# A change to a kernel

A Trainium2 kernel in raw Bass. Each change is traced through the code before it is run; then its result is given, and at the end why.

## The inputs

From the reference program:

~~~python
kernel_name = 'mk_adaln_d2_jaxref_r8_0ae4ef'
~~~

The reference program's inputs, by name, type and shape:

~~~text
L0_attn_x: float32 [4, 1024, 128]
L0_attn_Wxproj: float32 [96, 128]
L0_attn_Wdt: float32 [1, 64]
L0_attn_bdt: float32 [1]
L0_attn_Wxs: float32 [16, 128]
L0_attn_A_log: float32 [1, 16]
L0_attn_Wout: float32 [128, 16]
L0_attn_Dp: float32 [128]
L0_ffn_Wg: float32 [16, 128]
L0_ffn_W1: float32 [16, 128, 128]
L0_ffn_b1: float32 [16, 128]
L0_ffn_W2: float32 [16, 128, 128]
L0_ffn_b2: float32 [16, 128]
L0_ffn_W3: float32 [16, 128, 128]
L0_ffn_b3: float32 [16, 128]
L0_c: float32 [4, 128]
L0_wmod: float32 [128, 768]
L1_attn_Wq: float32 [128, 128]
L1_attn_Wk: float32 [128, 128]
L1_attn_Wv: float32 [128, 128]
L1_attn_Wo: float32 [128, 128]
L1_attn_rel_emb: float32 [32, 16]
L1_ffn_ln1_w: float32 [128]
L1_ffn_ln1_b: float32 [128]
L1_ffn_q_w: float32 [128, 128]
L1_ffn_q_b: float32 [128]
L1_ffn_k_w: float32 [128, 128]
L1_ffn_k_b: float32 [128]
L1_ffn_v_w: float32 [128, 128]
L1_ffn_v_b: float32 [128]
L1_ffn_o_w: float32 [128, 128]
L1_ffn_o_b: float32 [128]
L1_ffn_ln2_w: float32 [128]
L1_ffn_ln2_b: float32 [128]
L1_ffn_router_w: float32 [128, 16]
L1_ffn_fc1_w: float32 [16, 128, 512]
L1_ffn_fc1_b: float32 [16, 512]
L1_ffn_fc2_w: float32 [16, 512, 128]
L1_ffn_fc2_b: float32 [16, 128]
L1_c: float32 [4, 128]
L1_wmod: float32 [128, 768]
~~~

## The kernel

This version passes the check below. Parts that the changes do not touch are left out, as marked.

~~~python
from contextlib import ExitStack
import concourse.bass as bass
from concourse import mybir
F32 = mybir.dt.float32
BF16 = mybir.dt.bfloat16
I32 = mybir.dt.int32
ALU = mybir.AluOpType
ACT = mybir.ActivationFunctionType
AX = mybir.AxisListType
P = 128
B, L, D = 4, 1024, 128
TOK = B * L
NT = TOK // P
TB = L // P
CH = 512
# ... lines 16 to 19 left out
SP = 32
E = 16
H, HD = 16, 8
HG = 4
NG = H // HG
VA = HD + 1
# ... lines 26 to 32 left out
C_ID, C_TRI, C_MA, C_MB = 0, 128, 256, 384
# ... lines 34 to 40 left out
        self.eng, self.sem, self.at, self.base = eng, sem, 0, 0
# ... lines 42 to 49 left out
def load_and_modulate(nc, k, m):
    with ExitStack() as c:
# ... lines 52 to 63 left out
        chain = nc.alloc_semaphore("mod_chain")
# ... lines 65 to 119 left out
def measure(nc, k, src, tiles):
    for t in tiles:
        ins = nc.vector.bn_stats(k.stats[:, t, :], src[:, t, :])
    return ins
# ... lines 124 to 137 left out
def normalise(nc, k, tag, src, dst, scale_of, shift_of, loads, measured=0):
    QT = CH // P
    SLOTS = 4
    with ExitStack() as c:
        def sb(name, shape, dt=F32):
            return c.enter_context(nc.sbuf_tensor(tag + name, shape, dt))
        mean, var, rstd, dif, shift = (sb(n, [P, NT]) for n in ("mean", "var", "rstd", "dif", "shift"))
        xn = sb("xn", [P, SLOTS, QT, D])
        var_ready, sd_ready, chain, rstd_ready, dve_xn, pool_xn, turned, kept = (
            nc.alloc_semaphore(tag + n) for n in ("var_r", "sd", "chain", "rstd", "dve_xn", "pool_xn", "turned", "kept"))
# ... lines 148 to 194 left out
def scan_sublayer(nc, k, m):
    with ExitStack() as c:
        def sb(name, shape, dt=F32):
            return c.enter_context(nc.sbuf_tensor("ss_" + name, shape, dt))
# ... lines 199 to 207 left out
        loaded, dtw, dtw_kept, proj, chain, act_done, y_ready, aready = (
            nc.alloc_semaphore("ss_" + n) for n in
# ... lines 210 to 220 left out
        with nc.Block() as block:
            @block.tensor
            def _(pe):
# ... lines 224 to 236 left out
                for t in range(NT):
                    b, bank = t // TB, t // 4
# ... lines 239 to 300 left out
def first_mixture(nc, k, m, by_distance):
    GR, PER, TOPG, TOPK, ROUTE = 4, E // 4, 2, 4, 2.5
    with ExitStack() as c:
        def sb(name, shape, dt=F32):
            return c.enter_context(nc.sbuf_tensor("gm_" + name, shape, dt))
# ... lines 306 to 320 left out
        (gate_in, loaded, logits, sig, chain, w_ready, w_turned, wT_ready, b2_done, y_begun, up, silu, prod, down,
         added, gated_step) = (
            nc.alloc_semaphore("gm_" + n) for n in
# ... lines 324 to 526 left out
def attention_inputs(nc, m, a, c):
    def sb(name, shape):
        return c.enter_context(nc.sbuf_tensor(a.tag + name, shape, F32))
    a.w, a.bias, a.vb = sb("w", [P, 3, D]), sb("bias", [P, 2]), sb("vb", [P, D])
    a.w_in = nc.alloc_semaphore(a.tag + "w_in")
    a.loads = [nc.alloc_semaphore(a.tag + f"loads{g}") for g in range(NG)]
    def loads(sp):
        sp.dma_start(a.w[:], m[a.tag + "w"]).then_inc(a.w_in, 16)
        sp.dma_start(a.bias[:], m[a.tag + "bias"]).then_inc(a.w_in, 16)
        sp.dma_start(a.vb[:], m[a.tag + "vb"].broadcast_to([P, D])).then_inc(a.w_in, 16)
        if a.causal:
            sp.dma_start(a.ob[:].rearrange("p b d -> p (b d)"), m["ca_ob"].broadcast_to([P, D])).then_inc(a.w_in, 16)
    return loads
def projection(nc, k, a):
# ... lines 541 to 548 left out
    stored = [nc.alloc_semaphore(tag + f"stored{s}") for s in range(2)]
    part1, rest1, part2, rest2 = (
        [nc.alloc_semaphore(tag + f"{n}{o}") for o in "qk"] for n in ("part1_", "rest1_", "part2_", "rest2_"))
# ... lines 552 to 554 left out
    def sync(sp):
        for b in range(B):
            for n in range(3):
                for o in range(2):
                    sp.wait_ge((part1, part2, rest2)[n][o], PER * (b + 1))
                    sp.dma_start(a.qk[o, :, n if o else 2 - n, :, b * L:(b + 1) * L],
                                 parts[:, b % 2, o, n, :]).then_inc(stored[b % 2], 16)
            if b == 1:
                sp.wait_ge(stored[0], 6 * 16)
                load_operands(sp, k, a, 0, 0)
        for s in range(2):
            sp.wait_ge(stored[s], B // 2 * 6 * 16)
# ... lines 567 to 585 left out
    def scalar(act):
        act.wait_ge(halved, 2)
        for i in range(NCH + 1):
            for o in range(2):
                if i < NCH:
                    act.wait_ge(done, 2 * i + o + 1)
                    if i >= 2 * PER:
                        act.wait_ge(stored[i // PER % 2], i // (2 * PER) * 6 * 16)
# ... lines 594 to 599 left out
        for s in range(2):
            act.wait_ge(stored[s], B // 2 * 6 * 16)
# ... lines 602 to 611 left out
    def vector(dve):
        dve.wait_ge(loaded, (4 if a.causal else 3) * 16)
        nc.vector.tensor_scalar(w[:, 0, :], w[:, 0, :], HD ** -0.5, None, ALU.mult).then_inc(halved, 1)
        nc.vector.tensor_scalar(bias[:, 0:1], bias[:, 0:1], HD ** -0.5, None, ALU.mult).then_inc(halved, 1)
        nc.vector.memset(a.v[:, :, :, HD:VA], 1.0).then_inc(ones_set, 1)
# ... lines 617 to 633 left out
ROWS = 6 * HD
NLOAD = 12 * 16
def load_operands(sp, k, a, b, g):
    for base in range(2):
        for o in range(2):
            row = 64 * base
            for n in (3, 2, 1):
                start = a.qk[o, g * HG + base, 3 - n if o == 0 else 0, :, bass.ds(b * L, L)]
                rows = bass.AP(start.tensor, start.offset, [[TOK, n * HD], [2 * 3 * HD * TOK, 2], [1, L]])
                slot = (k.qop, k.kop)[o][row:row + n * HD, g, :, :]
                sp.dma_start(slot, rows).then_inc(a.loads[g], 16)
                row += n * HD
def attend(nc, k, m, a):
    causal, tag = a.causal, a.tag + "at_"
    RING = 16
    RP = RING // HG
    LAG = 2
# ... lines 651 to 654 left out
    NU = B * NG
    NPAIR = HG // 2
    HB = CH // P
# ... lines 658 to 662 left out
        for half in range(2):
# ... lines 664 to 670 left out
    PIECES = pieces()
    NP_ = len(PIECES)
    NB_ = NP_ * HG
    NQ_ = NP_ * NPAIR
    half_of = [half for half, segs in PIECES]
    last_of = {half: max(n for n in range(NP_) if half_of[n] == half) for half in range(2)}
# ... lines 677 to 685 left out
        half, segs = PIECES[n]
# ... lines 687 to 729 left out
    ITEMS = turn_list()
    turned_at = {(u, half): x for x, (u, half, t) in enumerate(ITEMS) if t is None}
    reduced_by = {(u, half): max(x for x, it in enumerate(ITEMS) if it[:2] == (u, half) and it[2]) for u in range(NU) for half in range(2)}
    def plan():
# ... lines 734 to 745 left out
        for u, half, t in ITEMS:
# ... lines 747 to 768 left out
        for s in range(NU * NQ_):
            u, n, pair = s // NQ_, s % NQ_ // NPAIR, s % NPAIR
# ... lines 771 to 776 left out
            if pair == 0 and n in (LAG, last_of[0] + 1 + LAG):
                act += 0.59
            for _ in range(2):
                act = max(act, pe + 0.2) + 0.117 + width(n) * 0.000835
                exped.append(act)
            vn = (n - LAG) % NP_
            values = value_cost(vn, pair)
            due = exped[e + 3 - NBANK] + 0.1 if e + 3 >= NBANK else pe
            while x < len(ITEMS) and ITEMS[x][0] <= u + 1:
                cost = top_cost(ITEMS[x][2])
                ready = read[x - 2] + 0.1
                if ITEMS[x][2] is None:
                    ready = max(ready, read[reduced_by[ITEMS[x][:2]]] + 0.35)
                late = now[s] - due_at[x]
                if (late < LATE or not s // NQ_) and (ready > pe + 0.05 or late < 0 and pe + cost[0] + values > due):
                    break
                put(s)
            pe += values
# ... lines 795 to 803 stand in the diff
        def sem(name):
            return nc.alloc_semaphore(tag + name)
        qop, kop, loads, m_wo = k.qop, k.kop, a.loads, m[a.tag + "wo"]
        top = sb("top", [P, 2, 2, 2, NPAIR, HB])
        negm = sb("negm", [HG * HB, 2, P], BF16)
        ring = a.ring = sb("ring", [P, RING, CH])
        a.low = sb("low", [P, 2 * 3 * TB * HG * 32])
# ... lines 811 to 824 stand in the diff
                               ("a_filled", "a_read", "joined", "b_filled", "exped", "scaled",
                                "pv_done", "o_copied", "vs_zero", "vs_ready"))
        A_BANK, B_BANK, O_BANK = 0, 4, 7
        JOINS = 1 if causal else 2
        FLIPS = 0 if causal else H * NEAR // CH
        flipped, near_kept = sem("flipped"), sem("near_kept")
        if FLIPS:
            near_flat = a.near[:].rearrange("p h q -> p (h q)")
        def where(u):
            return u // NG, u % NG
        def slot_of(x):
            return A_BANK + 2 * (x % 2)
        def bank_of(u, t):
            return (u * NB_ + t) % NBANK
        def ring_of(u, n):
            return (u * NP_ + n) % RP
        first = projection(nc, k, a)
        with nc.Block() as block:
            @block.sync
            def _(sp):
                first.sync(sp)
                def largest(u, half):
                    b, g = where(u)
                    sp.wait_ge(a_read, turned_at[u, half] + 1)
                    for pair in range(NPAIR):
                        for base in range(2):
                            row, at = 64 * base + ROWS, (base * NPAIR + pair) * HB
                            sp.dma_start(qop[row:row + 1, g, pair, half * CH:(half + 1) * CH],
                                         negm[at:at + HB, half, :]).then_inc(mrow[g][half], 16)
                def store(u, half):
                    b, g = where(u)
                    sp.wait_ge(o_copied, 2 * u + half + 1)
                    for j in range(HG):
                        sp.dma_start(a.o[b, g * HG + j, :, half * CH:(half + 1) * CH],
                                     osb[32 * j:32 * j + VA, half * CH:(half + 1) * CH]).then_inc(stored[half], 16)
                def load(u):
# ... lines 861 to 892 stand in the diff
                    u, n = s // NQ_, s % NQ_ // NPAIR
                    if s % NQ_ == 0 and u + 2 < NU:
                        load(u + 2)
# ... lines 896 to 912 stand in the diff
                first.tensor(pe)
                def top_turn(x):
                    u, half, t = ITEMS[x]
                    b, g = where(u)
                    slot = slot_of(x)
                    if t is None:
                        if x >= 2:
                            pe.wait_ge(a_read, max(x - 1, reduced_by[u, half] + 1))
                        if half == 1 or not causal:
                            pe.wait_ge(joined, u * JOINS + half * (JOINS - 1) + 1)
                        nc.tensor.transpose(k.ps[0:HG * HB, slot, 0:P], top[:, 0, half, :, :, :].rearrange("p s r i -> p (s r i)"),
                                            k.cst[:, C_ID:C_ID + P]).then_inc(a_filled, 1)
                        return
                    if half == 0:
                        pe.wait_ge(loads[g], (b + 1) * NLOAD)
                    if x >= 2:
                        pe.wait_ge(a_read, x - 1)
                    pair, i, k0, k1 = t
                    diag = causal and k0 <= i * P < k1
                    for s in range(2):
                        rows = slice(64 * s, 64 * s + ROWS)
                        ins = nc.tensor.matmul(k.ps[:, slot + s, 0:k1 - k0], qop[rows, g, pair, i * P:(i + 1) * P],
# ... lines 935 to 937 left out
                    ins.then_inc(a_filled, 1)
                def add_mask(slot, at):
                    for part in range(2):
                        for s in range(2):
                            rows = slice(64 * s, 64 * s + 64)
# ... lines 943 to 945 left out
                def score_pair(u, n, pair):
# ... lines 947 to 949 left out
                    if n == first_of[half] and pair == 0:
                        pe.wait_ge(mrow[g][half], (b + 1) * HG * 16)
                    if u * NB_ + t + 1 >= NBANK:
                        pe.wait_ge(exped, u * NB_ + t + 2 - NBANK)
                    for i, q0, q1, at in segs:
                        for s in range(2):
                            rows = slice(64 * s, 64 * s + ROWS + 1)
# ... lines 957 to 960 left out
                def value_turn(u, n, part):
                    half = half_of[n]
                    parts = value_parts(n)
                    if part == 0:
                        if n == 0:
                            pe.wait_ge(vs_ready, u + 1)
                        if n == first_of[half] and (u or half):
                            pe.wait_ge(o_copied, 2 * u + half)
                        pe.wait_ge(exped, u * NB_ + (n + 1) * HG)
                        if n in NEARS:
                            pe.wait_ge(scaled, u * len(NEARS) + NEARS.index(n) + 1)
                    for x, (var, i, s0, s1, at) in enumerate(parts[part]):
                        for j in range(HG):
                            ins = nc.tensor.matmul(k.ps[32 * j:32 * j + 32, O_BANK, s0 - half * CH:s1 - half * CH],
                                                   vs[:, u % 2, var, i, j, :], ring[:, ring_of(u, n) * HG + j, at:at + s1 - s0],
                                                   start=(n == first_of[half] and part == 0 and x == 0),
                                                   stop=(n == last_of[half] and x == len(parts[part]) - 1 and (part == 1 or not parts[1])),
                                                   skip_group_check=True)
                    if part == 1 or not parts[1]:
                        ins.then_inc(pv_done, 1)
                def flip(f):
                    if f >= NBANK:
# ... lines 983 to 997 stand in the diff
                        flip(x // 2)
                if FLIPS:
                    pe.wait_ge(near_kept, FLIPS)
                for u in range(NU):
                    for n in range(NP_):
                        owner, vn = (u, n - LAG) if n >= LAG else (u - 1, NP_ - LAG + n)
                        for pair in range(NPAIR):
# ... lines 1005 to 1028 stand in the diff
                            pb, pg = where(u - 1)
                            dve.wait_ge(mrow[pg][half], (pb + 1) * HG * 16)
                        nc.vector.tensor_scalar(negm[:, half, :], k.ps[0:HG * HB, slot, 0:P], -1.0, None, ALU.mult).then_inc(a_read, 1)
                        continue
                    pair, i, k0, k1 = t
                    nc.vector.tensor_reduce(top[:, k0 // CH, half, :, pair, i % HB], k.ps[:, slot:slot + 2, 0:k1 - k0],
                                            AX.X, ALU.max).then_inc(a_read, 1)
                    if x == reduced_by[u, half] and (half == 1 or not causal):
                        dve.wait_ge(a_read, x + 1)
# ... lines 1038 to 1077 stand in the diff
                for f in range(FLIPS):
                    act.wait_ge(flipped, f + 1)
                    nc.scalar.copy(near_flat[:, f * CH:(f + 1) * CH], k.ps[:, B_BANK + f % NBANK, :]).then_inc(near_kept, 1)
                def copy_out(u, half):
                    if u:
                        act.wait_ge(stored[half], u * HG * 16)
                    act.wait_ge(pv_done, u * NP_ + last_of[half] + 1)
                    nc.scalar.copy(osb[:, half * CH:(half + 1) * CH], k.ps[:, O_BANK, :]).then_inc(o_copied, 1)
                for u in range(NU):
                    for t in range(NB_):
                        n = t // HG
                        if t == LAG * HG and u:
                            copy_out(u - 1, 1)
                        if t == (last_of[0] + 1 + LAG) * HG:
                            copy_out(u, 0)
                        if t % 2 == 0:
                            act.wait_ge(b_filled, u * NQ_ + t // 2 + 1)
                        if t % HG == 0 and u * NP_ + n >= RP:
                            act.wait_ge(pv_done, u * NP_ + n + 1 - RP)
                        nc.scalar.activation(ring[:, ring_of(u, n) * HG + t % HG, 0:width(n)],
                                             k.ps[:, B_BANK + bank_of(u, t), 0:width(n)], ACT.Exp).then_inc(exped, 1)
                copy_out(NU - 1, 1)
            @block.gpsimd
            def _(pool):
# ... lines 1102 to 1111 left out
                def next_values(u):
                    if u == NU - 1:
                        return
                    if u:
                        pool.wait_ge(pv_done, u * NP_)
                    values(u + 1)
                def select(u, n):
                    pool.wait_ge(exped, u * NB_ + (n + 1) * HG)
                    pool.sem_inc(piece_in, 1)
                    s = ring_of(u, n) * HG
                    for i, q0, q1, at in PIECES[n][1]:
                        if q0 == i * P:
                            w = ring[:, s:s + HG, at:at + P]
                            ins = nc.gpsimd.affine_select(w, w, [[0, HG], [1, P]], ALU.is_ge, 0.0, base=0,
                                                          channel_multiplier=-1)
                    ins.then_inc(scaled, 1)
                def weigh(u, n):
                    i, q0, q1, at = PIECES[n][1][0]
                    lo, hi = near(n)
                    for j in range(HG):
                        pool.wait_ge(exped, u * NB_ + n * HG + j + 1)
                        w = ring[:, ring_of(u, n) * HG + j, lo - q0:hi - q0]
                        ins = nc.gpsimd.tensor_tensor(w, w, a.near[:, u % NG * HG + j, lo - (i - 1) * P:hi - (i - 1) * P], ALU.mult)
                    ins.then_inc(scaled, 1)
# ... lines 1136 to 1141 stand in the diff
                    for n in NEARS:
                        if n == NEARS[len(NEARS) // 2]:
                            next_values(u)
                        if causal:
# ... lines 1146 to 1153 stand in the diff
            return c.enter_context(nc.sbuf_tensor("rb_" + name, shape, F32))
        self.nc, self.k = nc, k
        self.near, self.left, self.right = sb("near", [P, H, NEAR]), sb("left", [P, H]), sb("right", [P, H])
        self.rel, self.top, self.strip = sb("rel", [NBK, H]), sb("top", [H, 1]), sb("strip", [H, STRIP])
        self.rel_in, self.picked, self.top_ready, self.strip_ready, self.strip_out, self.spread = (
            nc.alloc_semaphore("rb_" + n) for n in ("rel_in", "picked", "top", "strip_r", "strip_out", "spread"))
    def load(self, sp, m):
        sp.dma_start(self.rel[:], m["rel_emb"]).then_inc(self.rel_in, 16)
    def spread_out(self, sp):
        dram = self.k.strip_dram
        sp.wait_ge(self.strip_ready, 1)
        sp.dma_start(dram, self.strip[:]).then_inc(self.strip_out, 16)
        sp.wait_ge(self.strip_out, 16)
        sp.dma_start(self.near[:], bass.AP(dram.tensor, 0, [[1, P], [STRIP, H], [1, NEAR]])).then_inc(self.spread, 16)
        sp.dma_start(self.left[:], bass.AP(dram.tensor, STRIP - 1, [[0, P], [STRIP, H]]),
                     allow_slow_non_contiguous=True).then_inc(self.spread, 16)
        sp.dma_start(self.right[:], bass.AP(dram.tensor, 0, [[0, P], [STRIP, H]]),
                     allow_slow_non_contiguous=True).then_inc(self.spread, 16)
        sp.wait_ge(self.spread, 48)
    def pick(self, pe, bank):
        pe.wait_ge(self.rel_in, 16)
        self.nc.tensor.matmul(self.k.ps[0:H, bank, :], self.rel[:], self.k.cst[0:NBK, C_OH:C_OH + STRIP],
                              start=True, stop=True).then_inc(self.picked, 1)
    def largest(self, dve, bank):
        dve.wait_ge(self.picked, 1)
        self.nc.vector.tensor_reduce(self.top[:], self.k.ps[0:H, bank, :], AX.X, ALU.max, negate=True).then_inc(self.top_ready, 1)
    def exps(self, act, bank):
        act.wait_ge(self.top_ready, 1)
        self.nc.scalar.activation(self.strip[:], self.k.ps[0:H, bank, :], ACT.Exp, bias=self.top[:]).then_inc(self.strip_ready, 1)
def biased_attention(nc, k, m, by_distance):
    a = Core()
    a.tag, a.causal = "ba_", False
# ... lines 1186 to 1191 left out
            def sb(name, shape, dt=F32):
                return c.enter_context(nc.sbuf_tensor("ba_" + name, shape, dt))
# ... lines 1194 to 1197 left out
def modulate(nc, k, tag, src, dst, row_scale, row_shift, loads):
    with ExitStack() as c:
        def sb(name, shape, dt=F32):
            return c.enter_context(nc.sbuf_tensor(tag + name, shape, dt))
        mean, var, rstd, dif, shift = (sb(n, [P, NT]) for n in ("mean", "var", "rstd", "dif", "shift"))
        var_ready, sd_ready, chain, rstd_ready, dve_plain, scaled, last_scaled = (
            nc.alloc_semaphore(tag + n) for n in ("var_r", "sd", "chain", "rstd", "dve_plain", "scaled", "last_scaled"))
# ... lines 1205 to 1208 left out
        with nc.Block() as block:
            block.sync(loads)
            @block.vector
            def _(dve):
# ... lines 1213 to 1215 left out
                for b in range(B - 1):
# ... lines 1217 to 1219 left out
                    dve.wait_ge(dve_plain, (b + 1) * TB // 2)
# ... lines 1221 to 1240 left out
def route(nc, k, m, r):
    with ExitStack() as c:
        def sb(name, shape, dt=F32):
            return c.enter_context(nc.sbuf_tensor("ro_" + name, shape, dt))
        wr, trash, ids = r.wr, r.trash, r.ids
        mean, var, rstd, dif, shift = (sb(n, [P, NT]) for n in ("mean", "var", "rstd", "dif", "shift"))
        var_ready, sd_ready, rstd_ready, dve_plain, act_plain = (
            nc.alloc_semaphore("ro_" + n) for n in ("var_r", "sd", "rstd", "dve_plain", "act_plain"))
# ... lines 1249 to 1259 left out
        logits, e_ready, chain, ch_ready, counts, turned, moved = (
            nc.alloc_semaphore("ro_" + n) for n in
            ("logits", "e_ready", "chain", "ch_ready", "counts", "turned", "moved"))
        ex_go, to_ready, ids_set, copied, gated_h = (
            nc.alloc_semaphore("ro_" + n) for n in ("ex_go", "to_ready", "ids_set", "copied", "gated_h"))
# ... lines 1265 to 1270 left out
        with nc.Block() as block:
            block.sync(r.loads)
            @block.tensor
            def _(pe):
                def turn(i):
# ... lines 1276 to 1281 left out
                    ins.then_inc(turned, 1)
# ... lines 1283 to 1298 left out
            def _(act):
# ... lines 1300 to 1302 left out
                for i in range(NCH + 1):
# ... lines 1304 to 1307 left out
                    if i:
                        act.wait_ge(turned, i)
# ... lines 1310 to 1319 left out
            def _(pool):
                pool.wait_ge(loaded, 48)
                for i in range(2):
                    nc.gpsimd.tensor_copy(r.xt[:, i, :, D:D + 1].bitcast(I32), ids[:, i, :].unsqueeze(2)).then_inc(ids_set, 1)
# ... lines 1324 to 1332 left out
            def _(dve):
# ... lines 1334 to 1393 left out
                for b in range(B):
                    h = r.hidden[:, b * TB:(b + 1) * TB, :]
                    xs = k.x[:, b * TB:(b + 1) * TB, :]
                    vec.tensor_tensor(h, h, k.row[:, 2, b:b + 1, :].broadcast_to([P, TB, D]), ALU.mult).then_inc(gated_h, 1)
# ... lines 1398 to 1401 left out
        nc.gpsimd.indirect_dma_start(k.rows_in, bass.IndirectOffsetOnAxis(ap=r.to[:, i, t:t + 1], axis=0),
                                     r.xt[:, i, t, :], None).then_inc(r.sent, 16)
# ... lines 1404 to 1407 left out
def experts(nc, k, m, r):
    QT, FB = CAP // P, FF // P
    with ExitStack() as c:
        def sb(name, shape, dt=F32):
            return c.enter_context(nc.sbuf_tensor("ex_" + name, shape, dt))
        fc1, fc2, b1, b2 = r.fc1, r.fc2, r.b1, r.b2
        xi = sb("xi", [P, 2, QT, D + 1])
        to = sb("to", [P, E, QT, 1], I32)
# ... lines 1416 to 1418 left out
        back = k.qop[:].rearrange("p g a n -> p (g a n)").bitcast(F32).rearrange("p (i n j d) -> p i n j d", i=2, n=4, j=4)
        consts_in = r.consts_in
        turned, xT_ready, up, act_done, down, eo_ready = (
            nc.alloc_semaphore("ex_" + n) for n in
# ... lines 1423 to 1426 left out
        first, both, gated, summed, ids_kept, x_stored = (
            nc.alloc_semaphore("ex_" + n) for n in ("first", "both", "gated", "summed", "ids_kept", "x_stored"))
        with nc.Block() as block:
            @block.gpsimd
            def _(pool):
# ... lines 1432 to 1436 left out
                for n in range(NCH):
# ... lines 1438 to 1440 left out
                    nc.gpsimd.tensor_tensor(y, y, k.row[:, 2, b:b + 1, :].broadcast_to([P, 4, D]), ALU.mult).then_inc(gated, 1)
            @block.sync
            def _(sp):
                def rows(e, s):
                    sp.dma_start(xi[:, s, :, :], k.rows_in[bass.ds(e * CAP, CAP), :].rearrange("(q p) d -> p q d", p=P)).then_inc(x_in[s], 16)
# ... lines 1446 to 1467 left out
                for n in range(NCH):
                    if n >= 4:
                        sp.wait_ge(summed, n - 3)
# ... lines 1471 to 1474 left out
                for n in range(NCH):
                    sp.wait_ge(summed, n + 1)
# ... lines 1477 to 1479 left out
            def _(pe):
                def turn(e, s, n):
# ... lines 1482 to 1486 left out
                    ins.then_inc(turned, 1)
# ... lines 1488 to 1545 left out
            def _(dve):
                dve.wait_ge(consts_in, 32)
                def turned_in(e, s, n):
                    dve.wait_ge(turned, e + 1)
# ... lines 1550 to 1552 left out
                    nc.vector.tensor_copy(to[:, bass.ds(e, 1), :, :].rearrange("p a q b -> p (a q) b"), xi[:, s, :, D:D + 1].bitcast(I32)).then_inc(ids_kept, 1)
# ... lines 1554 to 1561 left out
                def pair(i):
# ... lines 1563 to 1566 left out
                def add(n):
# ... lines 1568 to 1570 left out
                    nc.vector.tensor_tensor(xs, xs, back[:, 1, n % 4, :, :], ALU.add).then_inc(summed, 1)
# ... lines 1572 to 1591 left out
    a.tag, a.causal = "ca_", True
    r = Core()
    with ExitStack() as c:
        def sb(name, shape, dt=F32):
            return c.enter_context(nc.sbuf_tensor("cs_" + name, shape, dt))
# ... lines 1597 to 1599 left out
        a.ob = sb("ob", [P, 1, D])
# ... lines 1601 to 1619 left out
        r.to = sb("to", [P, 2, NT], I32)
# ... lines 1621 to 1641 left out
        def sb(name, shape, dt=F32):
            return c.enter_context(nc.sbuf_tensor(name, shape, dt))
        k = Core()
        k.ps = c.enter_context(nc.psum_tensor("ps", [P, 8, CH], F32))
        k.x = sb("x_tok", [P, NT, D])
        k.hT = sb("hT", [P, TOK])
        k.cst = sb("cst", [P, C_W])
# ... lines 1649 to 1652 left out
        k.qop = sb("qop", [P, NG, 2, L], BF16)
        k.kop = sb("kop", [P, NG, 2, L], BF16)
        k.half = sb("half", [P, 2, 2, P], BF16)
# ... lines 1656 to 1671 left out
def constants():
# ... lines 1673 to 1680 left out
    half = a[:, C_HALF:C_W].reshape(P, 2, 2, P)
    for part in range(2):
        for base in range(2):
            rows = slice(64 * part, 64 * part + 64)
# ... lines 1685 to 1756 left out
~~~

## The check

Each version is built for the chip and then run in the instruction-level simulator with its race detector on. The run must end, and the outputs must be finite and agree with the reference within bounds. A version can fail by a data race, a semaphore race, a deadlock, NaN or inf, wrong values, a read of memory that it has not written, or a refusal by the build. The simulator fills memory that was never written with NaN and refuses most reads of bytes that still belong to an earlier tile.

## Change 1, to the kernel above

~~~diff
--- before.py
+++ after.py
@@ -795,9 +795,22 @@
         return steps, before_first
     STEPS, BEFORE_FIRST = plan()
     last_step = max(s for s in range(len(STEPS)) if STEPS[s])
-    JOIN_STEPS = [last_step + 4, last_step + 8, last_step + 13]
-    OUT_STEP = min(s for s in range(len(STEPS)) for x in STEPS[s] if ITEMS[x][0] == NU - 1) + 4
-    first_of_last = min(x for x in range(len(ITEMS)) if ITEMS[x][0] == NU - 1)
+    LAST = (NU - 1) * NQ_
+    FETCH_STEP = (NU - 3) * NQ_ + (LAG + 2) * NPAIR
+    LAST_FETCH = max(last_step + 1, LAST + LAG * NPAIR)
+    if causal:
+        INVERT_AT = {min(x for s in range(FETCH_STEP + 5 + 5 * b, len(STEPS)) for x in STEPS[s]): b for b in range(B - 1)}
+        OUT_STEP, SPREAD_STEP = FETCH_STEP + 20, FETCH_STEP + 22
+        LATE_AT = {LAST + 1: ("join", 0, 0), LAST + 3: ("join", 0, 1), LAST + 5: ("join", 1, 0), LAST + 7: ("join", 1, 1),
+                   LAST + 9: ("join", 2, 0), LAST + 11: ("join", 2, 1), LAST + 13: ("turn", 3, 0), LAST + 16: ("back", 3, 0),
+                   LAST + 19: ("join", 3, 0)}
+    else:
+        INVERT_AT = {}
+        LATE_AT = {LAST + 17: ("join", 0, 0), LAST + 19: ("join", 0, 1), LAST + 21: ("join", 1, 0), LAST + 23: ("turn", 3, 0),
+                   LAST + 25: ("join", 1, 1), LAST + 26: ("back", 3, 0), LAST + 28: ("join", 2, 0), LAST + 30: ("join", 2, 1),
+                   LAST + 31: ("join", 3, 0)}
+    LATE_TURNS = [LATE_AT[s] for s in sorted(LATE_AT)] + [("turn", 3, 1), ("back", 3, 1), ("join", 3, 1)]
+    place = {turn: y for y, turn in enumerate(LATE_TURNS)}
     with ExitStack() as c:
         def sb(name, shape, dt=F32):
             return c.enter_context(nc.sbuf_tensor(tag + name, shape, dt))
@@ -811,14 +824,20 @@
         vs = a.low[:, 0:2 * NV * TB * HG * 32].rearrange("p (s v t h d) -> p s v t h d", s=2, v=NV, t=TB, h=HG)
         spare = qop[:, 0, :, :].rearrange("p r n -> p (r n)").bitcast(F32)
         wo = spare[:, 0:B * D].rearrange("p (b d) -> p b d", b=B)
-        few = spare[:, B * D:B * D + (B - 1) * P].rearrange("p (b q) -> p b q", b=B - 1)
+        few = spare[:, B * D:B * D + B * P].rearrange("p (b q) -> p b q", b=B)
         num = k.hT[:].rearrange("p (b q) -> p b q", b=B)
-        den = [num[:, B - 1, :]] + [qop[:, g, :, :].rearrange("p r n -> p (r n)").bitcast(F32) for g in (1, 2, 1)]
+        if causal:
+            den = [a.low[:, 2 * TB * HG * 32 + b * L:2 * TB * HG * 32 + (b + 1) * L] for b in range(B)]
+        else:
+            den = [num[:, B - 1, :]] + [qop[:, g, :, :].rearrange("p r n -> p (r n)").bitcast(F32) for g in (1, 2, 1)]
+        KEPT = (NG - 1) * HG * HD
+        inv = sb("inv", [P, HB * HG])
+        turned = sb("turned", [P, HB * HG, HD])
         osb = sb("osb", [P, L])
         mrow = [[sem(f"mrow{g}_{half}") for half in range(2)] for g in range(NG)]
         stored = [sem(f"stored{half}") for half in range(2)]
-        few_in, few_out, inverted, piece_in, wo_in, wo_ready, num_ready, summed, ob_added = (
-            sem(n) for n in ("few_in", "few_out", "inverted", "piece_in", "wo_in", "wo_ready", "num_ready", "summed", "ob_added"))
+        few_in, few_out, inverted, piece_in, wo_in, wo_ready, num_ready, late_filled, late_read, inv_ready, ob_added = (
+            sem(n) for n in ("few_in", "few_out", "inverted", "piece_in", "wo_in", "wo_ready", "num_ready", "late_filled", "late_read", "inv_ready", "ob_added"))
         num_in, den_in = ([sem(f"{n}{b}") for b in range(B)] for n in ("num_in", "den_in"))
         (a_filled, a_read, joined, b_filled, exped, scaled, pv_done, o_copied,
          vs_zero, vs_ready) = (sem(n) for n in
@@ -861,32 +880,43 @@
                     if u >= 3:
                         sp.wait_ge(pv_done, (u - 2) * NP_ - LAG)
                     load_operands(sp, k, a, *where(u))
+                def held(b):
+                    return KEPT if b == B - 1 else P
                 def sums_in(b):
-                    sp.dma_start(few[:, b % (B - 1), :], weight_sums(a, b)).then_inc(few_in, 16)
-                    sp.dma_start(num[:, b, :], bass.AP(a.o.tensor, b * H * VA * L, [[VA * L, H], [L, HD], [1, L]])).then_inc(num_in[b], 16)
+                    sp.dma_start(few[0:held(b), b, :], weight_sums(a, b, held(b))).then_inc(few_in, 16)
+                def num_load(b):
+                    n = held(b)
+                    sp.dma_start(num[0:n, b, :], bass.AP(a.o.tensor, b * H * VA * L, [[VA * L, n // HD], [L, HD], [1, L]])).then_inc(num_in[b], 16)
                 def sums_out(b):
-                    sp.dma_start(weight_sums(a, b), few[:, b % (B - 1), :]).then_inc(few_out, 16)
+                    sp.dma_start(weight_sums(a, b, held(b)), few[0:held(b), b, :]).then_inc(few_out, 16)
                 def spread(b):
-                    sp.wait_ge(few_out, (b + 1 if b == B - 1 else B - 1) * 16)
-                    sp.dma_start(den[b], bass.AP(a.o.tensor, b * H * VA * L + HD * L, [[VA * L, H], [0, HD], [1, L]])).then_inc(den_in[b], 16)
+                    n = held(b)
+                    sp.dma_start(den[b][0:n, :], bass.AP(a.o.tensor, b * H * VA * L + HD * L,
+                                                         [[VA * L, n // HD], [0, HD], [1, L]])).then_inc(den_in[b], 16)
                 def early_sums(s):
-                    if s == (NU - 3) * NQ_ + (LAG + 2) * NPAIR:
+                    if s == FETCH_STEP:
                         sp.wait_ge(pv_done, (NU - 3) * NP_)
                         for half in range(2):
                             sp.wait_ge(stored[half], (NU - 3) * HG * 16)
                         sp.dma_start(wo, m_wo.unsqueeze(1).broadcast_to([P, B, D])).then_inc(wo_in, 16)
                         for b in range(B - 1):
                             sums_in(b)
-                    if s == OUT_STEP:
-                        sp.wait_ge(inverted, 1)
+                        for b in range(B - 1):
+                            num_load(b)
+                    if causal and s == OUT_STEP:
+                        sp.wait_ge(inverted, B - 1)
                         for b in range(B - 1):
                             sums_out(b)
-                        spread(0)
-                        sp.wait_ge(pv_done, (NU - 2) * NP_)
-                        spread(1)
-                    if s == (NU - 1) * NQ_ + (LAG + 1) * NPAIR:
-                        sp.wait_ge(pv_done, (NU - 1) * NP_)
-                        spread(2)
+                    if causal and s == SPREAD_STEP:
+                        sp.wait_ge(few_out, (B - 1) * 16)
+                        for b in range(B - 1):
+                            spread(b)
+                    if s == LAST_FETCH:
+                        for half in range(2):
+                            sp.wait_ge(stored[half], (NU - 1) * HG * 16)
+                        sums_in(B - 1)
+                        if causal:
+                            num_load(B - 1)
                 load(1)
                 largest(0, 0)
                 for s in range(NU * NQ_ + (LAG + 1) * NPAIR):
@@ -896,17 +926,22 @@
                     for x in (STEPS[s] if s < len(STEPS) else ()):
                         if ITEMS[x][2] is None:
                             largest(*ITEMS[x][:2])
-                    if s % NPAIR == 0 and n == LAG and u:
+                    if s % NPAIR == 0 and n == LAG and 0 < u < NU:
                         store(u - 1, 1)
-                    if s % NPAIR == 0 and n == last_of[0] + 1 + LAG:
+                    if s % NPAIR == 0 and n == last_of[0] + 1 + LAG and u < NU - 1:
                         store(u, 0)
                     early_sums(s)
-                for half in range(2):
-                    sp.wait_ge(stored[half], NU * HG * 16)
-                sp.wait_ge(num_ready, B - 1)
-                sums_in(B - 1)
-                sp.wait_ge(inverted, 2)
-                sums_out(B - 1)
+                sp.wait_ge(inverted, B)
+                for b in range(B - 1 if causal else 0, B):
+                    sums_out(b)
+                sp.wait_ge(few_out, B * 16)
+                if not causal:
+                    sp.wait_ge(pv_done, (NU - 1) * NP_)
+                    for b in range(B - 1):
+                        spread(b)
+                    sp.wait_ge(num_ready, 1)
+                    num_load(B - 1)
+                    sp.wait_ge(num_ready, 2)
                 spread(B - 1)
             @block.tensor
             def _(pe):
@@ -983,15 +1018,33 @@
                         pe.wait_ge(near_kept, f - NBANK + 1)
                     nc.tensor.matmul(k.ps[:, B_BANK + f % NBANK, :], k.cst[:, C_FLIP:C_FLIP + P],
                                      near_flat[:, f * CH:(f + 1) * CH], start=True, stop=True).then_inc(flipped, 1)
-                def join_turn(b):
-                    x = len(ITEMS) + b
-                    pe.wait_ge(num_ready, b + 1)
-                    pe.wait_ge(*((wo_in, 16) if a.causal else (wo_ready, 1)))
-                    pe.wait_ge(a_read, x - 1)
-                    for t in range(TB):
-                        ins = nc.tensor.matmul(k.ps[:, slot_of(x) + t // 4, (t % 4) * P:(t % 4 + 1) * P], num[:, b, t * P:(t + 1) * P],
-                                               wo[:, b, :], start=True, stop=True)
-                    ins.then_inc(a_filled, 1)
+                def late_turn(kind, b, half):
+                    y = place[kind, b, half]
+                    if y == 0:
+                        pe.wait_ge(a_read, len(ITEMS))
+                    elif y >= 4:
+                        pe.wait_ge(late_read, y - 3)
+                    if kind == "turn":
+                        pe.wait_ge(o_copied, 2 * (NU - 1) + half + 1)
+                    elif kind == "back":
+                        pe.wait_ge(late_read, place["turn", b, half] + 1)
+                    else:
+                        pe.wait_ge(num_ready, b + 1)
+                        if b == B - 1:
+                            pe.wait_ge(late_read, place["back", b, half] + 1)
+                        pe.wait_ge(*((wo_in, 16) if causal else (wo_ready, 1)))
+                    for t in range(HB):
+                        q = half * HB + t
+                        out = k.ps[:, A_BANK + y % 4, t * P:(t + 1) * P]
+                        if kind == "turn":
+                            ins = nc.tensor.transpose(out, osb[:, q * P:(q + 1) * P], k.cst[:, C_ID:C_ID + P])
+                        elif kind == "back":
+                            ins = nc.tensor.matmul(k.ps[KEPT:P, A_BANK + y % 4, t * P:(t + 1) * P],
+                                                   turned[:, t * HG:(t + 1) * HG, :].rearrange("p j d -> p (j d)"),
+                                                   k.cst[:, C_ID:C_ID + P], start=True, stop=True)
+                        else:
+                            ins = nc.tensor.matmul(out, num[:, b, q * P:(q + 1) * P], wo[:, b, :], start=True, stop=True)
+                    ins.then_inc(late_filled, 1)
                 for x in range(BEFORE_FIRST):
                     top_turn(x)
                     if x % 2 and x // 2 < FLIPS:
@@ -1005,24 +1058,28 @@
                             score_pair(u, n, pair)
                             for x in STEPS[u * NQ_ + n * NPAIR + pair]:
                                 top_turn(x)
-                            if u * NQ_ + n * NPAIR + pair in JOIN_STEPS:
-                                join_turn(JOIN_STEPS.index(u * NQ_ + n * NPAIR + pair))
+                            if u * NQ_ + n * NPAIR + pair in LATE_AT:
+                                late_turn(*LATE_AT[u * NQ_ + n * NPAIR + pair])
                             if owner >= 0 and value_parts(vn)[pair]:
                                 value_turn(owner, vn, pair)
                 for n in range(NP_ - LAG, NP_):
                     for part in range(2):
                         if value_parts(n)[part]:
                             value_turn(NU - 1, n, part)
-                join_turn(B - 1)
+                for turn in LATE_TURNS[len(LATE_AT):]:
+                    late_turn(*turn)
             @block.vector
             def _(dve):
+                def invert(b):
+                    rows = few[0:KEPT if b == B - 1 else P, b, :]
+                    dve.wait_ge(few_in, (max(b, B - 2) + 1) * 16)
+                    nc.vector.reciprocal(rows, rows).then_inc(inverted, 1)
                 first.vector(dve)
                 for x, (u, half, t) in enumerate(ITEMS):
                     b, g = where(u)
                     slot = slot_of(x)
-                    if x == first_of_last:
-                        dve.wait_ge(few_in, (B - 1) * 16)
-                        nc.vector.reciprocal(few, few).then_inc(inverted, 1)
+                    if x in INVERT_AT:
+                        invert(INVERT_AT[x])
                     dve.wait_ge(a_filled, x + 1)
                     if t is None:
                         if u:
@@ -1038,40 +1095,82 @@
                         nc.vector.tensor_tensor(top[:, 0, half, :, :, :], top[:, 0, half, :, :, :], top[:, 1, half, :, :, :],
                                                 ALU.max).then_inc(joined, 1)
                 def weigh_sums(b):
+                    rows = slice(0, KEPT if b == B - 1 else P)
                     dve.wait_ge(num_in[b], 16)
                     dve.wait_ge(den_in[b], 16)
-                    nc.vector.tensor_tensor(num[:, b, :], num[:, b, :], den[b], ALU.mult).then_inc(num_ready, 1)
-                def add_rows(b):
-                    x = len(ITEMS) + b
-                    rows = a.dst[:, b * TB:(b + 1) * TB, :]
-                    dve.wait_ge(a_filled, x + 1)
-                    if a.causal:
-                        dve.wait_ge(ob_added, b + 1)
-                    nc.vector.tensor_tensor(rows, rows, k.ps[:, slot_of(x):slot_of(x) + 2, :].rearrange("p s (t d) -> p (s t) d", d=D),
-                                            ALU.add).then_inc(a_read, 1)
-                    dve.wait_ge(a_read, x + 1)
-                    measure(nc, k, a.dst, range(b * TB, (b + 1) * TB))
-                def add_bias(b):
-                    if a.causal:
-                        rows = a.dst[:, b * TB:(b + 1) * TB, :]
-                        nc.vector.tensor_tensor(rows, rows, a.ob[:].broadcast_to([P, TB, D]), ALU.add).then_inc(ob_added, 1)
+                    nc.vector.tensor_tensor(num[rows, b, :], num[rows, b, :], den[b][rows, :], ALU.mult).then_inc(num_ready, 1)
+                def filled(y):
+                    dve.wait_ge(late_filled, y + 1)
+                    return k.ps[:, A_BANK + y % 4, :]
+                def add_rows(b, half):
+                    y = place["join", b, half]
+                    bank = filled(y)
+                    if causal:
+                        dve.wait_ge(ob_added, B)
+                    rows = a.dst[:, b * TB + half * HB:b * TB + (half + 1) * HB, :]
+                    nc.vector.tensor_tensor(rows, rows, bank.rearrange("p (t d) -> p t d", d=D), ALU.add).then_inc(late_read, 1)
+                def measure_rows(b, half):
+                    dve.wait_ge(late_read, place["join", b, half] + 1)
+                    measure(nc, k, a.dst, range(b * TB + half * HB, b * TB + (half + 1) * HB))
+                def scale_turned(half):
+                    bank = filled(place["turn", B - 1, half]).rearrange("p (n d) -> p n d", d=32)
+                    nc.vector.reciprocal(inv[:], bank[:, :, HD]).then_inc(inv_ready, 1)
+                    dve.wait_ge(inv_ready, half + 1)
+                    nc.vector.tensor_tensor(turned[:], bank[:, :, 0:HD], inv[:].unsqueeze(2).broadcast_to([P, HB * HG, HD]),
+                                            ALU.mult).then_inc(late_read, 1)
+                def keep_back(half):
+                    y = place["back", B - 1, half]
+                    filled(y)
+                    nc.vector.tensor_copy(num[KEPT:P, B - 1, half * CH:(half + 1) * CH], k.ps[KEPT:P, A_BANK + y % 4, :]).then_inc(late_read, 1)
                 dve.wait_ge(wo_in, 16)
-                if not a.causal:
+                if causal:
+                    weigh_sums(0)
+                    weigh_sums(1)
+                    weigh_sums(2)
+                    add_rows(0, 0)
+                    add_rows(0, 1)
+                    add_rows(1, 0)
+                    invert(3)
+                    add_rows(1, 1)
+                    measure_rows(0, 0)
+                    measure_rows(0, 1)
+                    add_rows(2, 0)
+                    add_rows(2, 1)
+                    scale_turned(0)
+                    measure_rows(1, 0)
+                    measure_rows(1, 1)
+                    keep_back(0)
+                    weigh_sums(3)
+                    measure_rows(2, 0)
+                    measure_rows(2, 1)
+                else:
+                    for b in range(B):
+                        invert(b)
                     nc.vector.tensor_tensor(wo, wo, k.row[:, 1, :, :], ALU.mult).then_inc(wo_ready, 1)
-                weigh_sums(0)
-                add_bias(0)
-                weigh_sums(1)
-                add_bias(1)
-                add_rows(0)
-                weigh_sums(2)
-                add_bias(2)
-                add_bias(3)
-                add_rows(1)
-                add_rows(2)
-                dve.wait_ge(few_in, B * 16)
-                nc.vector.reciprocal(few[:, 0, :], few[:, 0, :]).then_inc(inverted, 1)
-                weigh_sums(3)
-                add_rows(3)
+                    weigh_sums(0)
+                    weigh_sums(1)
+                    weigh_sums(2)
+                    add_rows(0, 0)
+                    add_rows(0, 1)
+                    add_rows(1, 0)
+                    scale_turned(0)
+                    add_rows(1, 1)
+                    measure_rows(0, 0)
+                    measure_rows(0, 1)
+                    keep_back(0)
+                    measure_rows(1, 0)
+                    measure_rows(1, 1)
+                    weigh_sums(3)
+                    add_rows(2, 0)
+                    add_rows(2, 1)
+                    measure_rows(2, 0)
+                    measure_rows(2, 1)
+                add_rows(3, 0)
+                scale_turned(1)
+                measure_rows(3, 0)
+                keep_back(1)
+                add_rows(3, 1)
+                measure_rows(3, 1)
             @block.scalar
             def _(act):
                 first.scalar(act)
@@ -1136,6 +1235,10 @@
                 nc.gpsimd.memset(vs, 0.0).then_inc(vs_zero, 1)
                 pool.wait_ge(vs_zero, 1)
                 values(0)
+                if causal:
+                    for b in range(B):
+                        rows = a.dst[:, b * TB:(b + 1) * TB, :]
+                        nc.gpsimd.tensor_tensor(rows, rows, a.ob[:].broadcast_to([P, TB, D]), ALU.add).then_inc(ob_added, 1)
                 if FLIPS:
                     pool.wait_ge(near_kept, FLIPS)
                 for u in range(NU):
@@ -1146,8 +1249,8 @@
                             select(u, n)
                         else:
                             weigh(u, n)
-def weight_sums(a, b):
-    return bass.AP(a.o.tensor, b * H * VA * L + HD * L, [[VA * L, H], [P, L // P], [1, P]])
+def weight_sums(a, b, rows):
+    return bass.AP(a.o.tensor, b * H * VA * L + HD * L, [[VA * L, rows // HD], [P, L // P], [1, P]])
 class BiasByDistance:
     def __init__(self, nc, k, c):
         def sb(name, shape):
~~~

### Trace

1. The diff, hunk by hunk.
 - Plan constants: `JOIN_STEPS` goes. `FETCH_STEP`, `LAST_FETCH`, `INVERT_AT`, `LATE_AT`, `LATE_TURNS` and `place` arrive.
 - Buffers: `few` grows to B blocks, the causal `den` moves to `a.low`, and `inv` and `turned` are new. Semaphores `late_filled`, `late_read` and `inv_ready` replace `summed`.
 - Sync helpers: `sums_in`, `num_load`, `sums_out`, `spread`, `early_sums`, touching `few_in`, `few_out`, `num_in`, `den_in`.
 - Sync tail: the last unit is no longer stored; a new chain of waits follows.
 - Tensor: `late_turn` on banks 0 to 3, of kinds turn, back and join.
 - Vector: `invert`, half-batch `add_rows`, `scale_turned`, `keep_back`, in new orders for the causal and non-causal cases.
 - Pool: adds `a.ob` to `a.dst`. `weight_sums` takes a row count.

2. Extents. `spare` is 2*1024 bf16 = 1024 fp32 columns. `wo` takes 4*128 = 512 and `few` takes 512, which is an exact fit. `a.low` has 2*3*8*4*32 = 6144 columns; the causal `den` starts at 2048 and takes 4*1024, ending at 6144. `vs` ends at 2048 if NV is 1 for causal, but NV is in a line left out. `KEPT` = 3*4*8 = 96. `weight_sums(a, 3, 96)` gives 12 heads x 8 x 128, hence 96 partitions. `inv` and `turned` add 64 + 512 bytes per partition, and no total can be formed from the printed lines.

3. The last unit's path on chip. `turn` transposes `osb[:, q*P:(q+1)*P]`, 128x128 fp32, into 128 columns of one bank. Four of these fill the 512 columns. The view `"p (n d) -> p n d", d=32` has n = 16 = HB*HG, with column HD as the denominator. `back` has a stationary of 32 columns and an identity moving operand, and writes partitions 96 to 127. Start partition 96 is a legal column tile according to the Trainium skill's TensorE page. Partition 96 + 8j + d matches heads 12 to 15. `scale_turned` has one PSUM tensor input, which is allowed. Its read of `inv` follows `dve.wait_ge(inv_ready, half + 1)`. Operands legal.

4. Does the count of `late_read` follow `place`? Non-causal places: j00 0, j01 1, j10 2, turn30 3, j11 4, back30 5, j20 6, j21 7, j30 8, turn31 9, back31 10, j31 11. The Vector calls are add00, add01, add10, scale0, add11, keep0, add20, add21, add30, scale1, keep1, add31: the same order. Causal: six joins, turn 6, back 7, j30 8, and the Vector calls follow that order too. Bank reuse: y = 4 waits for `late_read` 1, and y = 11 for 8. `turned` is rewritten by `scale_turned(1)` only after `keep_back(0)` has waited for the back matmul. These close.

5. Does Tensor stall for good? Causal `turn` at LAST+13 needs `o_copied` 31. Scalar copies half 0 after `pv_done` for `last_of[0]`, whose piece is consumed LAG pieces later. With three pieces in half 0 that is step LAST+9, before the turn. The non-causal numbers are 7, then LAST+19, against a turn at LAST+23. The joins at LAST+1 (causal) wait for `a_read, len(ITEMS)`, which requires `last_step` <= LAST+1. The causal entry LAST+19 needs NQ_ >= 20. The bodies of `plan` and `pieces` are left out, so neither can be settled here. The non-causal joins at LAST+17 depend on spreads issued after the sync loop. That loop now has no store of the last unit and does not wait for anything late. No cycle is visible.

6. DRAM stores. At `FETCH_STEP` sync waits for `stored[half]` (NU-3)*64, so units 0 to 12 are in DRAM; batches 0 to 2 need units 0 to 11. `pv_done` at 13*NP_ frees group 0 of `qop`, which `few` and `wo` overlay. At `LAST_FETCH` the wait is 15*64, and the last store it needs, `store(14, 1)`, comes at step LAST+4, before `early_sums` in the same iteration. Closed.

7. Aliases in the non-causal tail. `den[0]` is `num[:, 3, :]`. It is spread, read by `weigh_sums(0)`, and reloaded only after `sp.wait_ge(num_ready, 1)`. `keep_back(0)` writes partitions 96 to 127 of it later in Vector order. `den[3]` is `den[1]`, overwritten after `sp.wait_ge(num_ready, 2)`. `qop` groups 1 and 2 are free after `pv_done` (NU-1)*NP_. Closed.

8. Pool's bias add. `a.ob` was formerly read by Vector after `loaded`. Pool now reads it after `values(0)`, which reads `a.v`, and Vector writes `a.v` only after `dve.wait_ge(loaded, (4 if a.causal else 3) * 16)`. The Pool wait is left out, so the transitive order is probable, not shown. `add_rows` waits for `ob_added, B`.

9. DMA counts with one semaphore for several transfers. `num_in` and `den_in` are one per batch. `few_out`: causal waits for 48 on sync before the fourth transfer is issued, and non-causal issues four and waits for 64; both are full counts. `few_in` is shared by four loads: three at `FETCH_STEP`, the fourth by `sums_in(B - 1)` at `LAST_FETCH`. `invert` waits `(max(b, B - 2) + 1) * 16`, which is 48 for b = 0, 1, 2 and 64 for b = 3. Can the fourth load contribute to the 48?

10. Causal case: `sp.wait_ge(inverted, B - 1)` at `OUT_STEP` precedes `LAST_FETCH`, and `inverted` reaches 3 only after Vector has passed its three waits at 48. The fourth load is therefore issued after them. `OUT_STEP` is FETCH_STEP+20, about (NU-2)*20+8, below LAST. This closes the causal half.

11. Non-causal case: `INVERT_AT = {}`, and `if causal and s == OUT_STEP` skips the wait for `inverted`. The first `invert(0)` comes after all items and `dve.wait_ge(wo_in, 16)`. Before the fourth load sync waits only for `stored[half]` at 15*64. That chain is Scalar's `copy_out(14, 1)`, Tensor's `pv_done`, and the earlier scores. Vector's share of it ends with the items; no edge leads from Vector's pass of `few_in` 48 to sync's issue at `LAST_FETCH`. Sync itself never waits for `few_in`.

12. So four loads, 64 increments, may be in flight against a wait at 48. The Trainium skill's DMA page says an intermediate value does not tell which bytes have landed, that two DMAs in flight sharing one semaphore can satisfy an earlier count, and that completion on one issuing queue is not in order. For example 16 + 16 + 8 from the first three plus 8 from the fourth makes 48 while one block of `few` is partial. The old order avoided this: `sp.wait_ge(num_ready, B - 1)` stood before the old `sums_in(B - 1)`, and that wait went with the removed block. In time the first three loads have two units of work to finish, so values would likely come out right; the order still does not exist.

13. Weighing. Certain from the printed lines: in the non-causal instance the wait of 48 on `few_in` can be met by increments of the fourth load. The open points of steps 5 and 8 rest on omitted lines and look planned for. The forecast is that the race detector reports a semaphore race on `few_in` at the non-causal `invert(0)`, with the values themselves unlikely to be wrong.

Verdict before the run: it fails with a semaphore race (chance of passing: 22 in 100).

### Result

The version failed with a semaphore race.

~~~text
SemaphoreRace: SP (I-3188) increments semaphore 184:ba_at_few_in from 48 to 64 and is not ordered after DVE (I-10973)'s wait for it >= 48, which can be met by SP (I-3135) (incremented it to 16), SP (I-3136) (incremented it to 32), SP (I-3137) (incremented it to 48) and also by SP (I-3136) (incremented it to 32), SP (I-3137) (incremented it to 48) and this update: on hardware the wait may pass after either.
~~~

## Trying a fix

Steps 11 and 12 found it: SP's I-3188 is the non-causal fourth load, 48 to 64 on `ba_at_few_in`, unordered after DVE I-10973's wait for 48. The non-causal inverts must wait for all four loads; the causal count is already ordered by `inverted`.

~~~diff
--- before.py
+++ after.py
@@ -1073,5 +1073,5 @@
                 def invert(b):
                     rows = few[0:KEPT if b == B - 1 else P, b, :]
-                    dve.wait_ge(few_in, (max(b, B - 2) + 1) * 16)
+                    dve.wait_ge(few_in, (max(b, B - 2) + 1 if causal else B) * 16)
                     nc.vector.reciprocal(rows, rows).then_inc(inverted, 1)
                 first.vector(dve)
~~~

With 64 as the non-causal count, every increment of `few_in` is counted and none can stand in for another. No stall is added: sync reaches `LAST_FETCH` without waiting for `inverted`, and the first spread already needs all four inverts. No memory or semaphore is added. The remaining risk is a second fault behind this one, likely in the causal instance or in step numbers that rest on the left-out `plan`. Chance of passing: 72 in 100.

The patched version passed the check.

The run confirms that a count of 64 ends the non-causal race and that no wait stalls; this version was not run on a chip. It cures the fault, since all four loads are counted. The non-causal `invert(0)` to `invert(2)` can no longer run before the fourth load lands. The causal count of 48 stays sound through `inverted`, so no other printed place needs mending. The remark about `plan` guessed at left-out lines.

## Why change 1 failed

The message gives the deciding rule, and the Trainium skill's DMA page agrees: with transfers in flight on one semaphore, a count can be filled by a later one. Before the change, `sp.wait_ge(inverted, 1)` stood ahead of the fourth load in both instances and followed Vector's wait. On a chip `reciprocal` could read a block of `few` only partly landed; the lead of about two units makes this unlikely, but no run on a chip shows how often it happens.

The trace in hindsight. The forecast was right. Steps 9 to 12 decided it. Step 11 overstates with "sync waits only for `stored[half]` at 15*64": the loop also waits on `a_read` in `largest`, on `o_copied` in `store` and on `pv_done`. None of these depends on `invert(0)`, so the conclusion holds. The piece counts in step 5 ("three pieces", "7"), the 20 in step 10 and the body of `values` in step 8 rest on left-out lines. The 7 is also a slip if read as a count like "three pieces": seven pieces would give LAST+17 by the same rule, and LAST+19 needs `last_of[0]` to be 7, that is, eight pieces. The patched version's pass settles the doubts about stalls and order for the check.

To carry over. When a change moves a load earlier or makes a wait conditional, recheck every intermediate count on a semaphore shared by several DMAs: in each instance of the code the later DMA's increments must be ordered after the wait on the lower count, or after the increments which that wait counts, or the wait must count that DMA too.
